# A change to a kernel

A Trainium2 kernel in raw Bass. Each change is traced through the code before it is run; then its result is given, and at the end why.

## The inputs

From the reference program:

~~~python
kernel_name = 'mk_seq_preln_d1_jaxref_r4_864439'
_drawn_inputs = setup_inputs
def setup_inputs(seed: int=0):
    np.random.seed(seed)
    _w = jnp.asarray
    def _L0_attn_setup():
        import jax, jax.numpy as jnp
        import numpy as np
        EPS = 1e-08
        def elu_feature_map(x):
            return jax.nn.elu(x) + 1.0
        key = jax.random.key(seed)
        ks = jax.random.split(key, 5)
        B, S, D = (2, 1024, 256)
        scale = 1.0 / np.sqrt(D).astype(np.float32)
        x = jax.random.normal(ks[0], (B, S, D), dtype=jnp.float32)
        Wq = jax.random.normal(ks[1], (D, D), dtype=jnp.float32) * scale
        Wk = jax.random.normal(ks[2], (D, D), dtype=jnp.float32) * scale
        Wv = jax.random.normal(ks[3], (D, D), dtype=jnp.float32) * scale
        Wo = jax.random.normal(ks[4], (D, D), dtype=jnp.float32) * scale
        return {'x': x, 'Wq': Wq, 'Wk': Wk, 'Wv': Wv, 'Wo': Wo}
    _L0_attn_in = _L0_attn_setup()
    def _L0_ffn_setup():
        import jax, jax.numpy as jnp
        import numpy as np
        E, H, I = (8, 256, 128)
        NG, TKG, TOPK = (4, 2, 4)
        SCALE = 2.5
        def _mlp(x, wg, wu, wd):
            return jax.nn.silu(x @ wg) * (x @ wu) @ wd
        key = jax.random.key(seed)
        ks = jax.random.split(key, 8)
        s = 0.02
        return {'hidden_states': jax.random.normal(ks[0], (32, 64, H), jnp.float32), 'gate_w': jax.random.normal(ks[1], (E, H), jnp.float32) * np.float32(np.sqrt(2.0 / H)), 'correction_bias': jnp.zeros((E,), jnp.float32), 'Wg': jax.random.normal(ks[2], (E, H, I), jnp.float32) * s, 'Wu': jax.random.normal(ks[3], (E, H, I), jnp.float32) * s, 'Wd': jax.random.normal(ks[4], (E, I, H), jnp.float32) * s, 'Wg_s': jax.random.normal(ks[5], (H, I), jnp.float32) * s, 'Wu_s': jax.random.normal(ks[6], (H, I), jnp.float32) * s, 'Wd_s': jax.random.normal(ks[7], (I, H), jnp.float32) * s}
    _L0_ffn_in = _L0_ffn_setup()
    _d = {'L0_attn_x': _L0_attn_in['x'], 'L0_attn_Wq': _L0_attn_in['Wq'], 'L0_attn_Wk': _L0_attn_in['Wk'], 'L0_attn_Wv': _L0_attn_in['Wv'], 'L0_attn_Wo': _L0_attn_in['Wo'], 'L0_ffn_gate_w': _L0_ffn_in['gate_w'], 'L0_ffn_correction_bias': _L0_ffn_in['correction_bias'], 'L0_ffn_Wg': _L0_ffn_in['Wg'], 'L0_ffn_Wu': _L0_ffn_in['Wu'], 'L0_ffn_Wd': _L0_ffn_in['Wd'], 'L0_ffn_Wg_s': _L0_ffn_in['Wg_s'], 'L0_ffn_Wu_s': _L0_ffn_in['Wu_s'], 'L0_ffn_Wd_s': _L0_ffn_in['Wd_s']}
    _x0 = _d['L0_attn_x']
    _d['L0_attn_x'] = jax.random.normal(jax.random.fold_in(jax.random.key(seed), 1), (16, 512, 256), dtype=_x0.dtype)
    del _x0
    return _d
def setup_inputs(seed=0):
    import zlib
    import numpy as np
    out = dict(_drawn_inputs(seed))
    spreads = {'L0_ffn_correction_bias': (0.0, 0.8)}
    factors = {'L0_attn_Wq': 4.311,
     'L0_ffn_gate_w': 4.889,
     'L0_ffn_Wg': 3.602,
     'L0_ffn_Wu': 3.56,
     'L0_ffn_Wd': 3.563,
     'L0_ffn_Wg_s': 4.876,
     'L0_ffn_Wu_s': 4.775,
     'L0_ffn_Wd_s': 4.799}
    for name, (base, spread) in spreads.items():
        noise = np.random.default_rng([zlib.crc32(name.encode()), seed]).standard_normal(out[name].shape)
        drawn = base * np.exp(spread * noise) if base else spread * noise
        out[name] = jnp.asarray(drawn.astype(out[name].dtype))
    for name, factor in factors.items():
        out[name] = (out[name] * factor).astype(out[name].dtype)
    return out
~~~

## The kernel

This version passes the check below. Parts that the changes do not touch are left out, as marked.

~~~python
import concourse.bass as bass
from concourse import mybir
from contextlib import ExitStack
import numpy as np
B, S, D = 16, 512, 256
H, DH = 16, 16
E, FF = 8, 128
GROUPS, TOP_GROUPS, TOP_K = 4, 2, 4
ROUTE_SCALE = 2.5
LN_EPS, ATT_EPS, ROUTE_EPS = 1e-5, 1e-8, 1e-20
P = 128
# ... lines 12 to 44 stand in the diff
def linear_attention_moe(nc, x, w_qkvo, w_gate_up, w_down, w_router, bias, consts, out):
    f32, f32r = mybir.dt.float32, mybir.dt.float32r
    ALU, ACT, AX = mybir.AluOpType, mybir.ActivationFunctionType, mybir.AxisListType
    ctx = ExitStack()
    with ctx:
        def sb(name, shape, dt=f32):
            return ctx.enter_context(nc.sbuf_tensor(name, shape, dt))
        def ps(name, shape):
            return ctx.enter_context(nc.psum_tensor(name, shape, f32))
        def sem(name):
            return ctx.enter_context(nc.semaphore(name))
        wa_hi, wa_lo = (sb(f"wa_{n}", [P, KC, 4 * D], f32r) for n in ("hi", "lo"))
        wg_hi, wg_lo = (sb(f"wg_{n}", [P, SLOTS, 2, KC, FF], f32r) for n in ("hi", "lo"))
        wd_hi, wd_lo = (sb(f"wd_{n}", [P, SLOTS, D], f32r) for n in ("hi", "lo"))
        wr_parts = sb("wr_parts", [P, KC, 2, E], f32r)
        wr_raw = sb("wr_raw", [P, KC, E])
        bias_sb = sb("bias_sb", [P, E])
# ... lines 62 to 102 stand in the diff
        w_rec = sb("w_rec", [P, SUBS])
# ... lines 104 to 113 stand in the diff
        x_v = x.rearrange("b (s p) d -> b p s d", p=P)
        out_v = out.rearrange("b (s p) d -> b p s d", p=P)
        staged = [sem(f"staged{i}") for i in range(2)]
# ... lines 117 to 123 stand in the diff
        turn_hi = sem("turn_hi")
        exp_done = sem("exp_done")
        relu_done = sem("relu_done")
# ... lines 127 to 134 stand in the diff
        cw_ready = sem("cw_ready")
        cw_stored = sem("cw_stored")
        cw_loaded = [sem(f"cw_loaded{i}") for i in range(CW)]
        cw_used = sem("cw_used")
# ... lines 139 to 145 left out
        chain_a, chain_e = sem("chain_a"), sem("chain_e")
        def wait(eng, s, value):
            if isinstance(value, int) and value <= 0:
                return
            eng.wait_ge(s, value)
        def wait_filled(eng, b, part):
            eng.wait_ge(filled, USES * b + USE[part] + 1)
        def wait_drained(eng, b, *parts, fill=None):
            need = [0, 0]
            for part in parts:
                n = USE[part]
                need[n % 2] = max(need[n % 2], n // 2 + 1)
            if fill:
                n = USE[fill]
                need[n % 2] = max(need[n % 2], n // 2)
            for j in range(2):
                if need[j] or (fill and USE[fill] % 2 == j):
                    wait(eng, drained[j], USES // 2 * b + need[j])
# ... lines 164 to 169 stand in the diff
                step(SCHEDULE, k * 2 + 1, k, 1)
                step(SCHEDULE, k * 2 + 2, k + 1, 0)
            step(EXPERTS, B - 1, (B - 1) // 2, 1)
        PIECES = []
# ... lines 174 to 181 left out
        for s in range(0, SLOTS, 4):
            n = min(4, SLOTS - s)
            PIECES.append((w_down[:, s * D:(s + n) * D], n * D,
# ... lines 185 to 190 stand in the diff
            def load_x(b):
                sp.dma_start(x_in[:, :, :], x_v[b] if isinstance(b, int) else
                             x_v[bass.ds(b, 1)].rearrange("a p s d -> p (a s) d")).then_inc(x_loaded, 16)
# ... lines 194 to 196 left out
            sp.dma_start(wr_raw[:, :, :], w_router).then_inc(small_in, 16)
            for n, (src, cols, _, _) in enumerate(PIECES):
                if n >= 2:
                    sp.wait_ge(split_lo, n - 1)
# ... lines 201 to 208 stand in the diff
                        load_cw(b, parity, i + CW)
                    elif name == "ln2_stats":
                        wait_drained(sp, a, ("wo", 1))
                        next_x(a)
                    elif name == "weights_turn":
                        wait_drained(sp, a, ("weights_turn", 0))
                        sp.dma_start(cw_dram[pa].rearrange("e (s p) -> (e s) p", p=P), cw_t[:, :])\
                            .then_inc(cw_stored, 16)
                    elif name == "result":
                        sp.wait_ge(y_drained, 2 * b + 2)
                        sp.dma_start(out_v[b] if isinstance(b, int) else
                                     out_v[bass.ds(b, 1)].rearrange("a p s d -> p (a s) d"),
                                     x_mid[parity][:, :, :]).then_inc(out_sent[parity], 16)
            def next_x(a):
                load_x((a + 1) % B)
            def load_cw(b, parity, e):
# ... lines 225 to 227 left out
                sp.dma_start(cw_all[:, e % CW, :], cw_dram[parity, e].partition_broadcast(P))\
                    .then_inc(cw_loaded[e % CW], 16)
            run(step, sp)
            sp.wait_ge(out_sent[0], 16 * (B // 2))
            sp.wait_ge(out_sent[1], 16 * (B // 2))
# ... lines 233 to 243 stand in the diff
                    if e == 0:
                        act.wait_ge(g_drained, 2 * SLOTS * b + 2)
                    else:
                        act.wait_ge(cw_used, E * b + e)
# ... lines 248 to 255 stand in the diff
                        nc.scalar.activation(et[:, i % ET, :], g_bank[2 * i % GB][:, :], ACT.Tanh,
                                             scale=0.5).then_inc(tanh_done, 1)
                    elif name == "split":
# ... lines 259 to 281 stand in the diff
                        nc.scalar.activation(expo[:, n % 2, :], expo[:, n % 2, :], ACT.Exp, scale=-1.0)\
# ... lines 283 to 286 left out
                    elif name == "q_split":
                        wait_drained(act, a, ("q", i))
                        for j in range(2):
                            nc.scalar.activation(q_hi[:, i, j, :], qf[:, i, :], ACT.Copy,
                                                 scale=cst[:, C_EO + j:C_EO + j + 1]).then_inc(q_hi_done, 1)
                    elif name == "k_turn":
                        wait_filled(act, a, part)
# ... lines 294 to 299 stand in the diff
                            .then_inc(expn_done, 1)
                    elif name == "weights_turn":
                        wait_filled(act, a, part)
                        wait(act, cw_stored, 16 * a)
                        nc.scalar.activation(cw_t[:, :], bank_of(part)[0:E * SUBS, 0:P], ACT.Copy)\
                            .then_inc(drained[USE[part] % 2], 1)
# ... lines 306 to 312 stand in the diff
                    if e == 0:
                        return
                    r = (e - 1) % CW
                    pool.wait_ge(cw_loaded[r], 16 * (E // CW * b + (e - 1) // CW + 1))
                    pool.wait_ge(g_drained, 2 * SLOTS * b + 2 * e + 2)
                    nc.gpsimd.tensor_tensor(et[:, e % ET, :], et[:, e % ET, :], cw_all[:, r, :], ALU.mult)\
                        .then_inc(cw_used, 1)
                def h_low(e):
                    pool.wait_ge(h_hi_done, SLOTS * b + e + 1)
                    nc.gpsimd.tensor_tensor(h_lo[:, e % HR, :], et[:, e % ET, :],
                                            h_hi[:, e % HR, :].bitcast(f32), ALU.subtract)\
                        .then_inc(h_lo_done, 1)
                for name, i in parts:
                    if name == "up":
# ... lines 327 to 355 stand in the diff
                    m0, m1, v0, v1 = (stats[:, :, j] for j in (1, 4, 2, 5))
                    nc.vector.tensor_tensor(m_sum[:, :], m0, m1, ALU.add)
                    nc.vector.tensor_tensor(m_dif[:, :], m0, m1, ALU.subtract)
                    link(nc.vector.tensor_tensor(v_sum[:, :], v0, v1, ALU.add))
                    nc.vector.tensor_scalar(mean[:, :], m_sum[:, :], 0.5, None, ALU.mult)
                    nc.vector.scalar_tensor_tensor(m_dif[:, :], m_dif[:, :], 0.25, m_dif[:, :],
                                                   ALU.mult, ALU.mult)
# ... lines 363 to 369 stand in the diff
                                                       rstd[:, s:s + 1], ALU.subtract, ALU.mult)
                    last.then_inc(norm_ready, 1)
                def beaten(values, n, cmp, eq, before, rank):
# ... lines 373 to 376 left out
                    link(nc.vector.tensor_tensor(cmp[:, :, :, 1, :], eq[:, :, :, :],
                                                 before.unsqueeze(1).broadcast_to([P, SUBS, n, n]),
                                                 ALU.mult))
# ... lines 380 to 387 stand in the diff
                                                       g_bank[2 * i % GB][:, :], ALU.add, ALU.mult)\
# ... lines 389 to 395 left out
                    elif name == "result":
                        dve.wait_ge(down_done, SLOTS * b + SLOTS)
                        for j in range(2):
                            xm = x_mid[parity][:, 2 * j:2 * j + 2, :]
# ... lines 400 to 417 stand in the diff
                    elif name in ("k", "q"):
                        n = 2 * i + (name == "q")
                        dve.wait_ge(exp_done, 4 * a + n + 1)
                        dst = kf if name == "k" else qf
# ... lines 422 to 428 left out
                    elif name == "q_split":
                        for j in range(2):
                            dve.wait_ge(q_hi_done, 4 * a + 2 * i + j + 1)
                            nc.vector.scalar_tensor_tensor(q_lo[:, i, j, :], qf[:, i, :],
                                                           cst[:, C_EO + j:C_EO + j + 1],
                                                           q_hi[:, i, j, :].bitcast(f32),
                                                           ALU.mult, ALU.subtract).then_inc(q_lo_done, 1)
# ... lines 436 to 467 stand in the diff
                            wait(dve, out_sent[pa], 16 * half_of(b, half, parity))
                        nc.vector.tensor_tensor(x_mid[pa][:, 2 * i:2 * i + 2, :],
# ... lines 470 to 478 left out
                    elif name == "route":
# ... lines 480 to 497 left out
                        link(nc.vector.reciprocal(w_rec[:, :], w_sum[:, :]))
                        nc.vector.scalar_tensor_tensor(cw[:, :, :].rearrange("p e s -> p s e"), w_sel[:, :, :],
# ... lines 500 to 507 stand in the diff
        @block.tensor
        def _(pe):
# ... lines 510 to 517 left out
            WA, WG, WD = (wa_hi, wa_lo), (wg_hi, wg_lo), (wd_hi, wd_lo)
            AT = (at_hi, at_lo)
            ALL = slice(None)
            def step(parts, b, half, parity):
                a, pa = b + 1, 1 - parity
                XT, XA = (xt_hi[parity], xt_lo[parity]), (xt_hi[pa], xt_lo[pa])
                for name, i in parts:
                    part = (name, i)
                    if name in BANKED:
                        bk = bank_of(part)
# ... lines 528 to 534 stand in the diff
                        for kc in range(KC):
                            last = product(g_bank[n % GB][:, :], cols(WG, ALL, i, n % 2, kc, ALL),
                                           cols(XT, ALL, kc, ALL), kc == 0, kc == KC - 1)
                        last.then_inc(g_filled, 1)
                    elif name == "down":
# ... lines 540 to 544 left out
                        for s in range(SUBS):
                            last = product(y_bank[s // 2][:, s % 2, :],
                                           (h_hi[:, i % HR, s * P:(s + 1) * P], h_lo[:, i % HR, s * P:(s + 1) * P]),
# ... lines 548 to 561 stand in the diff
                                                       norm[:, s, (i % 2) * P:(i % 2 + 1) * P], ident)
                        last.then_inc(filled, 1)
                    elif name in ("v", "wo"):
                        if name == "v":
                            wait_drained(pe, a, ("turn", 0), ("turn", 1), fill=part)
# ... lines 567 to 573 stand in the diff
                            for kc in range(KC):
                                last = product(bk[:, j * D:(j + 1) * D], cols(AT, ALL, kc, slice(s * P, (s + 1) * P)),
# ... lines 576 to 584 left out
                    elif name == "k_turn":
                        wait_drained(pe, a, ("k", i), fill=part)
                        for c in range(SUBS - 1):
                            last = nc.tensor.transpose(bk[:, c * P:(c + 1) * P], kf[:, i, c * P:(c + 1) * P], ident)
                        last.then_inc(filled, 1)
# ... lines 590 to 597 stand in the diff
                        wait_drained(pe, a, fill=part)
# ... lines 599 to 601 left out
                        for j in range(2):
                            cs = slice((c0 + j) * P, (c0 + j + 1) * P)
                            last = product(bk[:, j * 2 * P:(j + 1) * 2 * P].rearrange("p (h q) -> p h q", h=2),
                                           (k_hi[rows, m, cs], k_lo[rows, m, cs]),
# ... lines 606 to 633 stand in the diff
                            ss = slice(s * P, (s + 1) * P)
                            dst = bk[:, s * 2 * E:(s + 1) * 2 * E]
                            for kc in range(KC):
# ... lines 637 to 639 left out
                                last = nc.tensor.matmul(dst[:, 0:E], XA[1][:, kc, ss], wr_parts[:, kc, 0, :],
                                                        start=False, stop=(kc == KC - 1), skip_group_check=True)
                        last.then_inc(filled, 1)
                    elif name == "weights_turn":
                        wait_drained(pe, a, fill=part)
                        pe.wait_ge(cw_ready, a + 1)
# ... lines 646 to 671 stand in the diff
    from concourse.bass_utils import run_bass_kernel_spmd
    g = {k.removeprefix("L0_"): np.asarray(v) for k, v in inputs.items()}
    qkvo = np.concatenate([g["attn_" + n].T for n in ("Wq", "Wk", "Wv", "Wo")], axis=1)
    gate = np.concatenate([g["ffn_Wg_s"][None], g["ffn_Wg"]])
    up = np.concatenate([g["ffn_Wu_s"][None], g["ffn_Wu"]])
    down = np.concatenate([g["ffn_Wd_s"][None], g["ffn_Wd"]])
# ... lines 678 to 697 left out
~~~

## The check

Each version is built for the chip and then run in the instruction-level simulator with its race detector on. The run must end, and the outputs must be finite and agree with the reference within bounds. A version can fail by a data race, a semaphore race, a deadlock, NaN or inf, wrong values, a read of memory that it has not written, or a refusal by the build. The simulator fills memory that was never written with NaN and refuses most reads of bytes that still belong to an earlier tile.

## Change 1, to the kernel above

~~~diff
--- before.py
+++ after.py
@@ -12,33 +12,49 @@
 SUBS = S // P
 KC = D // P
 MH = P // DH
-VW = DH + 1
+PAIRS = H // 2
 PER_G = E // GROUPS
 SLOTS = E + 1
 ET, HR, CW, SM, GB = 3, 3, 4, 8, 3
-def score_parts(m, half):
-    out = [("state", m * SUBS + c) for c in (2 * half, 2 * half + 1) if c]
-    return out + [("scores", 4 * (2 * m + half) + g) for g in range(4)]
-def value_parts(m, half):
-    return [("values", 2 * m + half)]
+def scores(j, g):
+    return [("scores", 4 * j + g)]
+def values(j, g):
+    return [("values", 4 * j + g)]
+def states(m):
+    return [("state", m * SUBS + c) for c in range(1, SUBS)]
+def scores_and_values(j, between):
+    out = []
+    for g in range(4):
+        out += scores(j, g) + values(j - 1, g)
+        out += between.get(g, [])
+    return out
 SCHEDULE = (
-    [("ln1_stats", 0), ("gate", 0), ("up", 0), ("ln1_apply", 0), ("split", 0), ("gate", 1), ("up", 1),
-     ("turn", 0), ("turn", 1), ("split", 1), ("down", 0), ("gate", 2),
-     ("v", 0), ("k", 0), ("v", 1), ("q", 0), ("k_split", 0), ("up", 2), ("k_turn", 0),
-     ("q_split", 0), ("k", 1), ("split", 2), ("q", 1), ("down", 1), ("k_split", 1), ("q_split", 1), ("k_turn", 1)]
-    + score_parts(0, 0) + [("gate", 3)] + value_parts(0, 0) + [("up", 3)]
-    + score_parts(0, 1) + [("down", 2), ("split", 3)] + value_parts(0, 1) + [("gate", 4)]
-    + score_parts(1, 0) + [("up", 4)] + value_parts(1, 0) + [("split", 4), ("down", 3)]
-    + score_parts(1, 1) + [("gate", 5)] + value_parts(1, 1) + [("up", 5), ("down", 4), ("split", 5), ("gate", 6)]
-    + [("turn", 2), ("turn", 3), ("up", 6), ("down", 5), ("wo", 0), ("wo", 1), ("split", 6), ("ln2_stats", 0),
-       ("gate", 7), ("up", 7), ("ln2_apply", 0), ("split", 7), ("down", 6),
-       ("turn", 4), ("turn", 5), ("gate", 8), ("router", 0), ("up", 8), ("route", 0), ("split", 8),
-       ("down", 7), ("down", 8), ("weights_turn", 0), ("result", 0)]
+    [("gate", 0), ("up", 0), ("turn", 0), ("turn", 1), ("split", 0), ("gate", 1),
+     ("k", 0), ("q", 0), ("up", 1), ("k", 1), ("q", 1), ("k_split", 0), ("q_split", 0), ("split", 1),
+     ("down", 0), ("v", 0), ("v", 1), ("k_split", 1), ("q_split", 1), ("gate", 2),
+     ("k_turn", 0), ("k_turn", 1), ("cum", 0), ("cum", 1), ("up", 2)]
+    + states(0) + scores(0, 0) + scores(0, 1) + [("split", 2), ("down", 1)] + scores(0, 2) + scores(0, 3)
+    + [("gate", 3)]
+    + scores_and_values(1, {1: [("den_turn", 0)], 2: [("up", 3)], 3: [("den_turn", 1)]})
+    + [("inter", 0), ("split", 3), ("down", 2)] + states(1)
+    + scores(2, 0) + scores(2, 1) + [("gate", 4)]
+    + scores(2, 2) + values(1, 0) + values(1, 1) + scores(2, 3) + values(1, 2) + values(1, 3)
+    + [("inter", 1), ("up", 4), ("down", 3), ("split", 4)]
+    + scores_and_values(3, {0: [("spread", 0)], 1: [("gate", 5)], 3: [("up", 5)]})
+    + [("inter", 2), ("split", 5), ("down", 4)]
+    + values(3, 0) + values(3, 1) + values(3, 2) + values(3, 3)
+    + [("inter", 3), ("gate", 6), ("spread", 1), ("up", 6), ("split", 6), ("down", 5),
+       ("wo", 0), ("wo", 1), ("ln2_stats", 0),
+       ("gate", 7), ("up", 7), ("ln2_apply", 0), ("down", 6), ("split", 7),
+       ("turn", 2), ("turn", 3), ("ln1_stats", 0), ("ln1_apply", 0), ("gate", 8), ("router", 0), ("up", 8),
+       ("route", 0), ("down", 7), ("split", 8), ("down", 8), ("weights_turn", 0), ("result", 0)]
 )
 EXPERT_PARTS = ("gate", "up", "split", "down", "result")
+FIRST_NORM = [("ln1_stats", 0), ("ln1_apply", 0)]
 ATTENTION = [x for x in SCHEDULE if x[0] not in EXPERT_PARTS]
 EXPERTS = [x for x in SCHEDULE if x[0] in EXPERT_PARTS]
-BANKED = ("turn", "v", "k", "q", "k_turn", "state", "scores", "wo", "router", "weights_turn")
+BANKED = ("turn", "v", "k", "q", "k_turn", "state", "scores", "den_turn", "spread", "wo", "router",
+          "weights_turn")
 USE = {x: n for n, x in enumerate(x for x in SCHEDULE if x[0] in BANKED)}
 USES = len(USE)
 assert USES % 2 == 0
@@ -62,41 +78,46 @@
         cst = sb("cst", [P, CONST_COLS])
         ident = cst[:, C_IDENT:C_IDENT + P]
         causal = cst[:, C_CAUSAL:C_CAUSAL + P]
-        block_mask = cst[:, C_BLOCK:C_BLOCK + MH * VW]
+        block_mask = cst[:, C_BLOCK:C_BLOCK + P]
+        one = cst[:, C_ONE:C_ONE + 1]
         before_e = cst[:, C_TIE_E:C_TIE_E + E * E].rearrange("p (a b) -> p a b", a=E)
         before_g = cst[:, C_TIE_G:C_TIE_G + GROUPS * GROUPS].rearrange("p (a b) -> p a b", a=GROUPS)
         power = cst[:, C_POW:C_POW + SUBS]
         x_in = sb("x_in", [P, SUBS, D])
         x_mid = [sb(f"x_mid{i}", [P, SUBS, D]) for i in range(2)]
-        norm = sb("norm", [P, SUBS, D])
+        norm1 = sb("norm1", [P, SUBS, D])
         at_hi, at_lo = (sb(f"at_{n}", [P, KC, S], f32r) for n in ("hi", "lo"))
+        num_t = sb("num_t", [P, KC, S])
+        norm2 = num_t[:, :, :].rearrange("p k (a d) -> p (k a) d", d=D)
         xt_hi, xt_lo = ([sb(f"xt_{n}{i}", [P, KC, S], f32r) for i in range(2)] for n in ("hi", "lo"))
         kf, qf = sb("kf", [P, KC, S]), sb("qf", [P, KC, S])
         expo = sb("expo", [P, 2, S])
         k_hi, k_lo = (sb(f"k_{n}", [P, KC, S], f32r) for n in ("hi", "lo"))
         q_hi, q_lo = (sb(f"q_{n}", [P, KC, 2, S], f32r) for n in ("hi", "lo"))
         k_tok = sb("k_tok", [P, KC, SUBS - 1, P])
-        v_aug = sb("v_aug", [P, SUBS, H, VW])
+        v_win = sb("v_win", [P, SUBS, PAIRS, 3, DH])
         scores = sb("scores", [P, SM, 4, P])
-        stage = scores[:, :, :, :].rearrange("p (a s) h q -> p a (s h q)", a=2)
-        st = sb("st", [P, 2, MH * VW])
-        st_new = sb("st_new", [P, MH * VW])
-        den = sb("den", [P, 2, MH])
-        rden = sb("rden", [P, 2, MH])
+        st = sb("st", [P, SUBS - 1, P])
+        st_new = sb("st_new", [P, P])
+        den = sb("den", [P, SUBS, MH])
+        rden = sb("rden", [P, KC, SUBS, MH])
         stats = sb("stats", [P, SUBS, 6])
         m_sum, m_dif, v_sum, mean = (sb(n, [P, SUBS]) for n in ("m_sum", "m_dif", "v_sum", "mean"))
         veps = sb("veps", [P, SUBS])
         rstd = sb("rstd", [P, SUBS])
+        spare = num_t[:, :, :].rearrange("p k n -> p (k n)")
+        def compared(at, n):
+            c, q = at + SUBS * n * 2 * n, SUBS * n * n
+            return (spare[:, at:c].rearrange("p (s a t b) -> p s a t b", s=SUBS, a=n, t=2),
+                    spare[:, c:c + q].rearrange("p (s a b) -> p s a b", s=SUBS, a=n))
+        e_cmp, e_eq = compared(0, E)
+        g_cmp, g_eq = compared(3 * SUBS * E * E, GROUPS)
         logit = sb("logit", [P, SUBS, E])
         sig = sb("sig", [P, SUBS, E])
         sig_c = sb("sig_c", [P, SUBS, E])
         g_sum = sb("g_sum", [P, SUBS, GROUPS])
-        g_cmp = sb("g_cmp", [P, SUBS, GROUPS, 2, GROUPS])
-        g_eq = sb("g_eq", [P, SUBS, GROUPS, GROUPS])
         g_rank = sb("g_rank", [P, SUBS, GROUPS])
         choice = sb("choice", [P, SUBS, E])
-        e_cmp = sb("e_cmp", [P, SUBS, E, 2, E])
-        e_eq = sb("e_eq", [P, SUBS, E, E])
         e_rank = sb("e_rank", [P, SUBS, E])
         w_sel = sb("w_sel", [P, SUBS, E])
         w_sum = sb("w_sum", [P, SUBS])
@@ -104,10 +125,11 @@
         cw = sb("cw", [P, E, SUBS])
         cw_t = sb("cw_t", [E * SUBS, P])
         cw_all = sb("cw_all", [P, CW, S])
+        stage = cw_all[:, :, :].rearrange("p (a s) n -> p a (s n)", a=2)
         et = sb("et", [P, ET, S])
         h_hi, h_lo = (sb(f"h_{n}", [P, HR, S], f32r) for n in ("hi", "lo"))
         bank = [ps(f"bank{i}", [P, S]) for i in range(2)]
-        o_bank = ps("o_bank", [P, 2, MH * VW])
+        o_bank = ps("o_bank", [P, S])
         g_bank = [ps(f"g_bank{i}", [P, S]) for i in range(GB)]
         y_bank = [ps(f"y_bank{i}", [P, 2, D]) for i in range(2)]
         cw_dram = nc.dram_tensor("cw_dram", [2, E, S], f32, kind="Internal").ap()
@@ -117,7 +139,7 @@
         small_in = sem("small_in")
         split_hi = sem("split_hi")
         split_lo = sem("split_lo")
-        ones_set = sem("ones_set")
+        zeros_set = sem("zeros_set")
         x_loaded = sem("x_loaded")
         filled = sem("filled")
         drained = [sem(f"drained{i}") for i in range(2)]
@@ -127,8 +149,14 @@
         k_hi_done, k_lo_done = sem("k_hi_done"), sem("k_lo_done")
         q_hi_done, q_lo_done = sem("q_hi_done"), sem("q_lo_done")
         state_done = sem("state_done")
+        values_done = sem("values_done")
         o_filled = sem("o_filled")
-        heads_done = sem("heads_done")
+        num_done = sem("num_done")
+        cum_done = sem("cum_done")
+        qk_done = sem("qk_done")
+        rden_done = sem("rden_done")
+        rden_wide = sem("rden_wide")
+        att_hi_done, att_lo_done = sem("att_hi_done"), sem("att_lo_done")
         var_ready, rstd_ready = sem("var_ready"), sem("rstd_ready")
         norm_ready = sem("norm_ready")
         expn_done = sem("expn_done")
@@ -164,6 +192,7 @@
         def bank_of(part):
             return bank[USE[part] % 2]
         def run(step, eng):
+            step(FIRST_NORM, -2, -1, 0)
             step(ATTENTION, -1, -1, 1)
             step(SCHEDULE, 0, 0, 0)
             with eng.Fori(0, (B - 2) // 2) as k:
@@ -185,6 +214,10 @@
                            wd_hi[:, s:s + n].rearrange("p s n -> p (s n)"),
                            wd_lo[:, s:s + n].rearrange("p s n -> p (s n)")))
         NP = len(PIECES)
+        SPLIT_EVERY = 4
+        def piece_after(parts, t):
+            n = KC + t // SPLIT_EVERY
+            return n if parts is ATTENTION and t % SPLIT_EVERY == 0 and n <= NP else None
         block = ctx.enter_context(nc.Block())
         @block.sync
         def _(sp):
@@ -201,8 +234,10 @@
                 sp.dma_start(stage[:, n % 2, 0:cols], src).then_inc(staged[n % 2], 16)
             def step(parts, b, half, parity):
                 a, pa = b + 1, 1 - parity
-                if parts is not ATTENTION:
-                    for e in range(4):
+                if parts is EXPERTS or parts is SCHEDULE:
+                    if isinstance(b, int) and b == 0:
+                        sp.wait_ge(split_lo, NP)
+                    for e in range(CW):
                         load_cw(b, parity, e)
                 for name, i in parts:
                     if name == "down" and i < E - CW:
@@ -233,11 +268,16 @@
             sp.wait_ge(x_loaded, 16 * (B + 1))
         @block.scalar
         def _(act):
-            for n, (_, cols, hi, _) in enumerate(PIECES):
-                act.wait_ge(staged[n % 2], 16 * (n // 2 + 1))
-                nc.scalar.activation(hi, stage[:, n % 2, 0:cols], ACT.Copy).then_inc(split_hi, 1)
-            act.wait_ge(small_in, 48)
-            nc.scalar.activation(wr_parts[:, :, 0, :], wr_raw[:, :, :], ACT.Copy).then_inc(split_hi, 1)
+            def weights_high(n):
+                if n < NP:
+                    _, cols, hi, _ = PIECES[n]
+                    act.wait_ge(staged[n % 2], 16 * (n // 2 + 1))
+                    nc.scalar.activation(hi, stage[:, n % 2, 0:cols], ACT.Copy).then_inc(split_hi, 1)
+                else:
+                    act.wait_ge(small_in, 48)
+                    nc.scalar.activation(wr_parts[:, :, 0, :], wr_raw[:, :, :], ACT.Copy).then_inc(split_hi, 1)
+            for n in range(KC):
+                weights_high(n)
             def step(parts, b, half, parity):
                 a, pa = b + 1, 1 - parity
                 def h_high(e):
@@ -248,8 +288,10 @@
                     wait(act, down_done, SLOTS * b + e - HR + 1)
                     nc.scalar.activation(h_hi[:, e % HR, :], et[:, e % ET, :], ACT.Copy)\
                         .then_inc(h_hi_done, 1)
-                for name, i in parts:
+                for t, (name, i) in enumerate(parts):
                     part = (name, i)
+                    if piece_after(parts, t) is not None:
+                        weights_high(piece_after(parts, t))
                     if name == "gate":
                         act.wait_ge(g_filled, 2 * SLOTS * b + 2 * i + 1)
                         wait(act, h_lo_done, SLOTS * b + i - ET + 1)
@@ -259,23 +301,22 @@
                         h_high(i)
                     elif name == "turn":
                         wait_filled(act, a, part)
-                        dst = at_hi if i < 4 else xt_hi[pa]
+                        dst = at_hi if i < 2 else xt_hi[pa]
                         nc.scalar.activation(dst[:, i % 2, :], bank_of(part)[:, :], ACT.Copy)\
                             .then_inc(turn_hi, 1)
                     elif name == "v":
                         if i == 0:
-                            act.wait_ge(ones_set, 1)
+                            act.wait_ge(zeros_set, 1)
                         wait_filled(act, a, part)
-                        nc.scalar.activation(v_aug[:, 2 * i:2 * i + 2, :, 0:DH],
-                                             bank_of(part)[:, :].rearrange("p (s h d) -> p s h d", s=2, h=H),
+                        nc.scalar.activation(v_win[:, 2 * i:2 * i + 2, :, 0:3:2, :]
+                                             .rearrange("p s g t d -> p (s g) t d"),
+                                             bank_of(part)[:, :].rearrange("p (g t d) -> p g t d", t=2, d=DH),
                                              ACT.Copy).then_inc(drained[USE[part] % 2], 1)
                     elif name in ("k", "q"):
                         n = 2 * i + (name == "q")
                         wait_filled(act, a, part)
-                        if n >= 2:
+                        if i > 0:
                             wait_drained(act, a, (name, i - 1))
-                        else:
-                            wait(act, drained[USE[(name, 1)] % 2], USES // 2 * (a - 1) + USE[(name, 1)] // 2 + 1)
                         nc.scalar.activation(expo[:, n % 2, :], bank_of(part)[:, :], ACT.Relu, scale=-1.0)\
                             .then_inc(relu_done, 1)
                         act.wait_ge(relu_done, 4 * a + n + 1)
@@ -294,6 +335,17 @@
                         nc.scalar.activation(k_tok[:, i, :, :].rearrange("p c d -> p (c d)"),
                                              bank_of(part)[:, 0:(SUBS - 1) * P], ACT.Copy)\
                             .then_inc(drained[USE[part] % 2], 1)
+                    elif name == "den_turn":
+                        act.wait_ge(rden_done, 2 * a + i + 1)
+                        nc.scalar.activation(expo[:, i, :].rearrange("p (a d) -> p a d", d=DH),
+                                             rden[:, i, :, :].rearrange("p s h -> p (s h)").unsqueeze(2)
+                                             .broadcast_to([P, S // DH, DH]), ACT.Copy).then_inc(rden_wide, 1)
+                    elif name == "inter" and i % 2 == 1:
+                        act.wait_ge(o_filled, 2 * a + i // 2 + 1)
+                        nc.scalar.activation(num_t[:, i // 2, :], o_bank[:, :], ACT.Copy).then_inc(num_done, 1)
+                    elif name == "spread":
+                        wait_drained(act, a, part)
+                        nc.scalar.activation(at_hi[:, i, :], num_t[:, i, :], ACT.Copy).then_inc(att_hi_done, 1)
                     elif name == "route":
                         wait_drained(act, a, ("router", 0))
                         nc.scalar.activation(sig[:, :, :], logit[:, :, :], ACT.Exp, scale=-1.0)\
@@ -306,7 +358,7 @@
             run(step, act)
         @block.gpsimd
         def _(pool):
-            nc.gpsimd.memset(v_aug[:, :, :, DH:VW], 1.0).then_inc(ones_set, 1)
+            nc.gpsimd.memset(v_win[:, :, :, 1, :], 0.0).then_inc(zeros_set, 1)
             def step(parts, b, half, parity):
                 a = b + 1
                 def weigh(e):
@@ -327,29 +379,35 @@
                         weigh(i)
                     elif name == "split":
                         h_low(i)
+                    elif name == "cum":
+                        pool.wait_ge(cum_done, 2 * a + i + 1)
+                        nc.gpsimd.tensor_tensor(expo[:, i, :], expo[:, i, :], qf[:, i, :], ALU.mult)\
+                            .then_inc(qk_done, 1)
                     elif name in ("ln1_apply", "ln2_apply"):
-                        n = 2 * a + (name == "ln2_apply")
-                        pool.wait_ge(var_ready, n + 1)
+                        pool.wait_ge(var_ready, 2 * a + (3 if name == "ln1_apply" else 2))
                         nc.gpsimd.tensor_tensor(rstd[:, :], veps[:, :], power, ALU.pow)\
                             .then_inc(rstd_ready, 1)
             run(step, pool)
         @block.vector
         def _(dve):
-            for n, (_, cols, hi, lo) in enumerate(PIECES):
+            def weights_low(n):
                 dve.wait_ge(split_hi, n + 1)
-                nc.vector.tensor_tensor(lo, stage[:, n % 2, 0:cols], hi.bitcast(f32), ALU.subtract)\
-                    .then_inc(split_lo, 1)
-            dve.wait_ge(split_hi, NP + 1)
-            nc.vector.tensor_tensor(wr_parts[:, :, 1, :], wr_raw[:, :, :],
-                                    wr_parts[:, :, 0, :].bitcast(f32), ALU.subtract).then_inc(split_lo, 1)
+                if n < NP:
+                    _, cols, hi, lo = PIECES[n]
+                    nc.vector.tensor_tensor(lo, stage[:, n % 2, 0:cols], hi.bitcast(f32), ALU.subtract)\
+                        .then_inc(split_lo, 1)
+                else:
+                    nc.vector.tensor_tensor(wr_parts[:, :, 1, :], wr_raw[:, :, :],
+                                            wr_parts[:, :, 0, :].bitcast(f32), ALU.subtract).then_inc(split_lo, 1)
             def step(parts, b, half, parity):
                 a, pa = b + 1, 1 - parity
-                own = [0]
+                own = [0 if parts is FIRST_NORM else CHAIN_A * a + CHAIN_NORM]
                 def link(ins):
                     own[0] += 1
                     ins.then_inc(chain_a, 1)
-                    dve.wait_ge(chain_a, CHAIN_A * a + own[0])
-                def layernorm_stats(src):
+                    dve.wait_ge(chain_a, own[0])
+                def layernorm_stats(src, n):
+                    wait(dve, norm_ready, n - 1)
                     for s in range(SUBS):
                         last = nc.vector.bn_stats(stats[:, s, :], src[:, s, :])
                     link(last)
@@ -363,7 +421,7 @@
                     link(nc.vector.tensor_scalar(v_sum[:, :], v_sum[:, :], 1.0 / D, LN_EPS, ALU.mult, ALU.add))
                     nc.vector.tensor_tensor(veps[:, :], m_dif[:, :], v_sum[:, :], ALU.add)\
                         .then_inc(var_ready, 1)
-                def layernorm_apply(src, n):
+                def layernorm_apply(src, norm, n):
                     dve.wait_ge(rstd_ready, n)
                     for s in range(SUBS):
                         last = nc.vector.tensor_scalar(norm[:, s, :], src[:, s, :], mean[:, s:s + 1],
@@ -380,8 +438,13 @@
                     link(nc.vector.tensor_reduce(rank[:, :, :],
                                                  cmp[:, :, :, :, :].rearrange("p s a t b -> p (s a) (t b)"),
                                                  AX.X, ALU.add))
-                for name, i in parts:
+                if parts is ATTENTION:
+                    for n in range(KC):
+                        weights_low(n)
+                for t, (name, i) in enumerate(parts):
                     part = (name, i)
+                    if piece_after(parts, t) is not None:
+                        weights_low(piece_after(parts, t))
                     if name == "gate":
                         dve.wait_ge(tanh_done, SLOTS * b + i + 1)
                         nc.vector.scalar_tensor_tensor(et[:, i % ET, :], et[:, i % ET, :], 1.0,
@@ -400,18 +463,18 @@
                             nc.vector.tensor_tensor(xm, xm, y_bank[j][:, :, :], ALU.add)\
                                 .then_inc(y_drained, 1)
                     elif name == "ln1_stats":
-                        dve.wait_ge(x_loaded, 16 * a + 16)
-                        layernorm_stats(x_in)
+                        dve.wait_ge(x_loaded, 16 * a + 32)
+                        layernorm_stats(x_in, 2 * a + 3)
                     elif name == "ln1_apply":
-                        layernorm_apply(x_in, 2 * a + 1)
+                        layernorm_apply(x_in, norm1, 2 * a + 3)
                     elif name == "ln2_stats":
                         wait_drained(dve, a, ("wo", 0), ("wo", 1))
-                        layernorm_stats(x_mid[pa])
+                        layernorm_stats(x_mid[pa], 2 * a + 2)
                     elif name == "ln2_apply":
-                        layernorm_apply(x_mid[pa], 2 * a + 2)
+                        layernorm_apply(x_mid[pa], norm2, 2 * a + 2)
                     elif name == "turn":
-                        dve.wait_ge(turn_hi, 6 * a + i + 1)
-                        dst, hi = (at_lo, at_hi) if i < 4 else (xt_lo[pa], xt_hi[pa])
+                        dve.wait_ge(turn_hi, 4 * a + i + 1)
+                        dst, hi = (at_lo, at_hi) if i < 2 else (xt_lo[pa], xt_hi[pa])
                         nc.vector.tensor_tensor(dst[:, i % 2, :], bank_of(part)[:, :],
                                                 hi[:, i % 2, :].bitcast(f32), ALU.subtract)\
                             .then_inc(drained[USE[part] % 2], 1)
@@ -436,32 +499,43 @@
                     elif name == "state":
                         c = i % SUBS
                         wait_filled(dve, a, part)
-                        dst = st[:, 1, :] if c == 1 else st_new[:, :]
+                        dst = st[:, 0, :] if c == 1 else st_new[:, :]
                         if c > 1:
                             wait(dve, state_done, 4 * a + 2 * (i // SUBS) + c - 2)
-                        nc.vector.tensor_tensor(dst, bank_of(part)[:, 0:MH * VW], block_mask, ALU.mult)\
+                        nc.vector.tensor_tensor(dst, bank_of(part)[:, 0:P], block_mask, ALU.mult)\
                             .then_inc(drained[USE[part] % 2], 1)
                         if c > 1:
                             wait_drained(dve, a, part)
-                            nc.vector.tensor_tensor(st[:, c % 2, :], st[:, (c - 1) % 2, :], st_new[:, :],
+                            nc.vector.tensor_tensor(st[:, c - 1, :], st[:, c - 2, :], st_new[:, :],
                                                     ALU.add).then_inc(state_done, 1)
+                    elif name == "cum":
+                        wait_drained(dve, a, ("k", 1), ("q", 1))
+                        nc.vector.tensor_tensor_scan(expo[:, i, :], one.broadcast_to([P, S]), kf[:, i, :], 0.0,
+                                                     ALU.mult, ALU.add).then_inc(cum_done, 1)
                     elif name == "scores":
                         wait_filled(dve, a, part)
-                        wait(dve, o_filled, 4 * a + (i - SM) // 4 + 1)
+                        wait(dve, values_done, 16 * a + i - SM + 1)
                         nc.vector.tensor_tensor(scores[:, i % SM, :, :],
                                                 bank_of(part)[:, :].rearrange("p (h q) -> p h q", h=4),
                                                 causal.unsqueeze(1).broadcast_to([P, 4, P]), ALU.mult)\
                             .then_inc(drained[USE[part] % 2], 1)
-                    elif name == "values":
-                        m, c = i // 2, 2 * (i % 2)
-                        o = o_bank[:, :, :].rearrange("p c (h d) -> p c h d", h=MH)
-                        dve.wait_ge(o_filled, 4 * a + i + 1)
-                        link(nc.vector.tensor_scalar(den[:, :, :], o[:, :, :, DH], ATT_EPS, None, ALU.add))
-                        link(nc.vector.reciprocal(rden[:, :, :], den[:, :, :]))
-                        nc.vector.tensor_tensor(
-                            norm[:, c:c + 2, m * P:(m + 1) * P].rearrange("p c (h d) -> p c h d", h=MH),
-                            o[:, :, :, 0:DH], rden[:, :, :].unsqueeze(3).broadcast_to([P, 2, MH, DH]),
-                            ALU.mult).then_inc(heads_done, 1)
+                    elif name == "den_turn":
+                        wait_filled(dve, a, part)
+                        nc.vector.tensor_reduce(den[:, :, :].rearrange("p s h -> p (s h)"),
+                                                bank_of(part)[:, :].rearrange("p (a d) -> p a d", d=DH),
+                                                AX.X, ALU.add).then_inc(drained[USE[part] % 2], 1)
+                        wait_drained(dve, a, part)
+                        link(nc.vector.tensor_scalar(den[:, :, :], den[:, :, :], ATT_EPS, None, ALU.add))
+                        nc.vector.reciprocal(rden[:, i, :, :], den[:, :, :]).then_inc(rden_done, 1)
+                        dve.wait_ge(rden_done, 2 * a + i + 1)
+                    elif name == "spread":
+                        wait_filled(dve, a, part)
+                        dve.wait_ge(num_done, 2 * a + i + 1)
+                        nc.vector.tensor_tensor(num_t[:, i, :], num_t[:, i, :], bank_of(part)[:, :], ALU.mult)\
+                            .then_inc(drained[USE[part] % 2], 1)
+                        dve.wait_ge(att_hi_done, 2 * a + i + 1)
+                        nc.vector.tensor_tensor(at_lo[:, i, :], num_t[:, i, :], at_hi[:, i, :].bitcast(f32),
+                                                ALU.subtract).then_inc(att_lo_done, 1)
                     elif name == "wo":
                         wait_filled(dve, a, part)
                         if i == 0:
@@ -500,8 +574,8 @@
                                                        ROUTE_SCALE,
                                                        w_rec[:, :].unsqueeze(2).broadcast_to([P, SUBS, E]),
                                                        ALU.mult, ALU.mult).then_inc(cw_ready, 1)
-                if parts is not EXPERTS:
-                    assert own[0] == CHAIN_A, own[0]
+                if isinstance(a, int) and "route" in dict(parts):
+                    assert own[0] == CHAIN_A * (a + 1) + CHAIN_NORM
             def half_of(b, half, parity):
                 return half + 1 if parity == 1 else half
             run(step, dve)
@@ -528,7 +602,7 @@
                     if name in ("gate", "up"):
                         n = 2 * i + (name == "up")
                         if i == 0 and name == "gate":
-                            wait_drained(pe, b, ("turn", 5))
+                            wait_drained(pe, b, ("turn", 3))
                         wait(pe, g_drained, 2 * SLOTS * b + n - GB + 1)
                         if isinstance(b, int) and b == 0:
                             pe.wait_ge(split_lo, KC + i // 2 + 1)
@@ -548,14 +622,11 @@
                                            cols(WD, ALL, i, ALL), i == 0 and s % 2 == 0, i == SLOTS - 1, shared=True)
                         last.then_inc(down_done, 1)
                     elif name == "turn":
-                        if i == 0:
-                            if isinstance(a, int) and a == 0:
-                                pe.wait_ge(small_in, 48)
-                            pe.wait_ge(norm_ready, 2 * a + 1)
-                        elif i in (2, 3):
-                            pe.wait_ge(heads_done, 4 * a + 4)
-                        elif i == 4:
-                            pe.wait_ge(norm_ready, 2 * a + 2)
+                        norm = norm1 if i < 2 else norm2
+                        if isinstance(a, int) and a == 0 and i == 0:
+                            pe.wait_ge(small_in, 48)
+                        if i % 2 == 0:
+                            pe.wait_ge(norm_ready, 2 * a + i // 2 + 1)
                         wait_drained(pe, a, fill=part)
                         for s in range(SUBS):
                             last = nc.tensor.transpose(bk[:, s * P:(s + 1) * P],
@@ -567,7 +638,8 @@
                             if isinstance(a, int) and a == 0:
                                 pe.wait_ge(split_lo, KC)
                         else:
-                            wait_drained(pe, a, ("turn", 2), ("turn", 3), fill=part)
+                            wait_drained(pe, a, fill=part)
+                            pe.wait_ge(att_lo_done, 2 * a + 2)
                         w0 = 2 * D if name == "v" else 3 * D
                         for j in range(2):
                             s = 2 * i + j
@@ -590,8 +662,8 @@
                     elif name == "state":
                         m, c = i // SUBS, i % SUBS
                         wait_drained(pe, a, ("k_turn", m), ("v", (c - 1) // 2), fill=part)
-                        nc.tensor.matmul(bk[:, 0:MH * VW], k_tok[:, m, c - 1, :],
-                                         v_aug[:, c - 1, m * MH:(m + 1) * MH, :].rearrange("p h d -> p (h d)"),
+                        nc.tensor.matmul(bk[:, 0:P].rearrange("p (g t d) -> p g t d", t=2, d=DH),
+                                         k_tok[:, m, c - 1, :], v_win[:, c - 1, m * 4:(m + 1) * 4, 0:3:2, :],
                                          start=True, stop=True).then_inc(filled, 1)
                     elif name == "scores":
                         m, c0, g = i // 8, 2 * (i // 4 % 2), i % 4
@@ -606,28 +678,45 @@
                                            (q_hi[rows, m, :, cs], q_lo[rows, m, :, cs]), True, True)
                         last.then_inc(filled, 1)
                     elif name == "values":
+                        j, g = i // 4, i % 4
+                        m = j // 2
+                        wait_drained(pe, a, ("scores", i), ("v", j % 2))
+                        if j % 2 == 0:
+                            wait(pe, num_done, 2 * a + m)
+                        for c in (2 * (j % 2), 2 * (j % 2) + 1):
+                            for h in range(2):
+                                last = nc.tensor.matmul(
+                                    o_bank[32 * g:32 * g + 32, c * P:(c + 1) * P],
+                                    v_win[:, c, 4 * m + g, h:h + 2, :].rearrange("p t d -> p (t d)"),
+                                    scores[:, i % SM, 2 * (c % 2) + h, :],
+                                    start=(c == 0 and h == 0), stop=False, skip_group_check=True)
+                        last.then_inc(values_done, 1)
+                    elif name == "inter":
                         m = i // 2
-                        wait(pe, heads_done, 4 * a + i)
-                        for c in (2 * (i % 2), 2 * (i % 2) + 1):
-                            r = c % 2
+                        for c in ((1,), (2, 3))[i % 2]:
                             if c == 1:
                                 wait_drained(pe, a, ("state", m * SUBS + 1))
-                            elif c > 1:
+                            else:
                                 pe.wait_ge(state_done, 4 * a + 2 * m + c - 1)
-                            if c:
-                                nc.tensor.matmul(o_bank[:, r, :], qf[:, m, c * P:(c + 1) * P], st[:, c % 2, :],
-                                                 start=(r == 0), stop=False, skip_group_check=True)
-                            for h in range(MH):
-                                n = 4 * i + h // 2
-                                if r == 0 and h % 2 == 0:
-                                    wait_drained(pe, a, ("scores", n), ("v", c // 2))
-                                last = nc.tensor.matmul(o_bank[:, r, h * VW:(h + 1) * VW],
-                                                        scores[:, n % SM, 2 * r + h % 2, :],
-                                                        v_aug[:, c, m * MH + h, :], start=(c == 0 and h == 0),
-                                                        stop=True, skip_group_check=True)
-                        last.then_inc(o_filled, 1)
+                            last = nc.tensor.matmul(o_bank[:, c * P:(c + 1) * P], st[:, c - 1, :],
+                                                    qf[:, m, c * P:(c + 1) * P], start=False, stop=True,
+                                                    skip_group_check=True)
+                        if i % 2 == 1:
+                            last.then_inc(o_filled, 1)
+                    elif name == "den_turn":
+                        wait_drained(pe, a, fill=part)
+                        pe.wait_ge(qk_done, 2 * a + i + 1)
+                        for s in range(SUBS):
+                            last = nc.tensor.transpose(bk[:, s * P:(s + 1) * P], expo[:, i, s * P:(s + 1) * P], ident)
+                        last.then_inc(filled, 1)
+                    elif name == "spread":
+                        wait_drained(pe, a, fill=part)
+                        pe.wait_ge(rden_wide, 2 * a + i + 1)
+                        for s in range(SUBS):
+                            last = nc.tensor.transpose(bk[:, s * P:(s + 1) * P], expo[:, i, s * P:(s + 1) * P], ident)
+                        last.then_inc(filled, 1)
                     elif name == "router":
-                        wait_drained(pe, a, ("turn", 4), ("turn", 5), fill=part)
+                        wait_drained(pe, a, ("turn", 2), ("turn", 3), fill=part)
                         if isinstance(a, int) and a == 0:
                             pe.wait_ge(split_lo, NP + 1)
                         for s in range(SUBS):
@@ -646,26 +735,29 @@
                         nc.tensor.transpose(bk[0:E * SUBS, 0:P], cw[:, :, :].rearrange("p e s -> p (e s)"), ident)\
                             .then_inc(filled, 1)
             run(step, pe)
-CHAIN_A = 30
+CHAIN_NORM = 3
+CHAIN_A = 2 * CHAIN_NORM + 2 + 16
 C_IDENT = 0
 C_CAUSAL = C_IDENT + P
 C_BLOCK = C_CAUSAL + P
-C_EO = C_BLOCK + MH * VW
+C_EO = C_BLOCK + P
 C_TIE_E = C_EO + 2
 C_TIE_G = C_TIE_E + E * E
 C_POW = C_TIE_G + GROUPS * GROUPS
-CONST_COLS = C_POW + SUBS
+C_ONE = C_POW + SUBS
+CONST_COLS = C_ONE + 1
 def constants():
     c = np.zeros((P, CONST_COLS), np.float32)
     p = np.arange(P)
     c[:, C_IDENT:C_IDENT + P] = np.eye(P)
     c[:, C_CAUSAL:C_CAUSAL + P] = p[None, :] >= p[:, None]
-    c[:, C_BLOCK:C_BLOCK + MH * VW] = (p[:, None] // DH) == (np.arange(MH * VW)[None, :] // VW)
+    c[:, C_BLOCK:C_BLOCK + P] = (p[:, None] // DH) == (p[None, :] // DH)
     c[:, C_EO] = (p // DH) % 2 == 0
     c[:, C_EO + 1] = (p // DH) % 2 == 1
     for at, n in ((C_TIE_E, E), (C_TIE_G, GROUPS)):
         c[:, at:at + n * n] = (np.arange(n)[None, :] < np.arange(n)[:, None]).reshape(-1)
     c[:, C_POW:C_POW + SUBS] = -0.5
+    c[:, C_ONE] = 1.0
     return c
 def kernel(**inputs):
     import concourse.bacc as bacc
~~~

### Trace

1. Diff inventory, in order.
- Constants and SCHEDULE: `VW` goes and `PAIRS` comes. "v" moves behind the "k" and "q" parts. "ln1_stats" and "ln1_apply" move late, behind "turn" 3. `FIRST_NORM`, "cum", "den_turn", "inter" and "spread" are added.
- Buffers: `norm` becomes `norm1`, plus `norm2` over `num_t`. The route scratch also goes over `num_t`, and `stage` over `cw_all`. `v_win`, `st`, `den`, `rden` and `o_bank` are reshaped.
- Semaphores: `zeros_set`, `values_done`, `num_done`, `cum_done`, `qk_done`, `rden_done`, `rden_wide`, `att_hi_done` and `att_lo_done` are new. `heads_done` goes.
- `run` begins with `step(FIRST_NORM, -2, -1, 0)`, and `piece_after` interleaves the weight splits with ATTENTION.
- sync: `load_cw` is issued behind `split_lo` >= NP. scalar, gpsimd, vector and tensor get matching branches.
- `CHAIN_A` and the constants table change, and `C_ONE` is appended.

2. Scratch aliasing. `spare` holds 2*512 = 1024 values. `e_cmp` takes 4*8*2*8 = 512 and `e_eq` 256, up to 768 = 3*SUBS*E*E. `g_cmp` takes 128 and `g_eq` 64, ending at 960, so it fits. `norm2` is [P,4,256] over the same bytes. Its readers are "turn" 2 and 3, and DVE drains both before "route". An earlier user is ACT's copy into `at_hi`, and DVE passes `att_hi_done` before "ln2_apply".

3. Chain counts. `layernorm_stats` links three times: bn_stats, the first `v_sum` and the scaled `v_sum`. The old total was 6 + 4*2 + 16 = 30. The new one has 6 + 2 + 16 = 24. FIRST_NORM starts at 0 and ends at 3. The a=0 step starts at 24*0+3 and ends at 27, which the assert demands. The a=1 step starts at 27. This agrees.

4. Norm counts. For a=-1, "ln1_apply" has n = 1. For a=0, ln2 has n = 2 and the next ln1 has n = 3. Pool waits for `var_ready` 1, 2, 3 in the same order. PE "turn" 0 waits for `norm_ready` 2a+1 = 1, and "turn" 2 for 2. For a=15, `norm_ready` 31 and 32 are met.

5. x counts. `x_loaded` reaches 16 for x 0. At a=0 the reload follows the drain of "wo" 1 and gives 32, and "ln1_stats" waits for 16*0+32. At a=15 it is 272 = 16*(B+1). In FIRST_NORM the wait is for 16*(-1)+32 = 16. This is consistent.

6. Operands of the early norm. Question: is everything it reads loaded? The pool branch runs `pool.wait_ge(var_ready, 1)` and then `tensor_tensor(rstd, veps, power, ALU.pow)`. `power` is `cst[:, C_POW:C_POW + SUBS]`, filled by a DMA. The sync block's visible `wr_raw` load increments `small_in`, and both PE and ACT wait for 48 before touching constants or `wr_raw`. So three small loads feed `small_in`, `cst` surely among them; its own load line is left out.

7. Who orders pool behind that DMA? Every pool line is printed: the memset, `weigh`, `h_low`, "cum" and this branch. None waits for `small_in`. The `var_ready` increment comes from DVE, whose earlier waits in FIRST_NORM are `x_loaded` >= 16 and its own `chain_a` values. ACT and PE do nothing in FIRST_NORM that DVE waits for. ACT's `act.wait_ge(small_in, 48)` now sits in `weights_high(NP)`, reached within ATTENTION.

8. Did the removed block supply the order? Before, DVE opened with all pieces and `dve.wait_ge(split_hi, NP + 1)`. That last increment follows ACT's `small_in` 48. So `var_ready` implied that the constants had landed. The diff moves this wait to `piece_after`, t=32 in ATTENTION if NP is 10, well after FIRST_NORM. The path is gone.

9. Could the x load's completion stand in for it? The Trainium skill's DMA page says that completion is not FIFO per issuing engine and that only the full semaphore count shows that all data landed. The x load is a separate DMA with its own semaphore, issued ahead of the constant load, so `x_loaded` says nothing about `cst`. The write of `cst` and Pool's read of `power` are unordered. In time the constants, about 470 floats per partition, probably land while x loads and bn_stats runs, so the value would likely be right. The missing order remains.

10. PE "k" 0 now precedes "v" 0. The visible "v" branch holds the waits for "turn" 0, "turn" 1 and `split_lo` KC. The "k"/"q" branch is left out. With only `fill`, USE of ("k", 0) is 2, so it would wait for `drained[0]` >= 1 and would not cover "turn" 1. Whether that branch has more waits cannot be told. It would add a second race of the same kind.

11. Staging over `cw_all`. At b=0 sync waits for `split_lo` NP before `load_cw`, which closes the overlap with the last stage reads. ATTENTION has more than 40 parts, so t up to 32 covers n up to 10. No cycle appears: DVE's wait for `split_hi` n+1 has ACT's same piece at the same t.

12. PSUM `o_bank`. The first "values" of each row group starts with `start=(c == 0 and h == 0)` on partitions 32g to 32g+31, a separate quadrant per g, so the clears stay apart. The h=1 write adds on set bits, and later columns find clear bits and overwrite. "inter" then adds over columns 128 to 511, bits set. ACT reads after `o_filled`, and the next start waits for `num_done` 2a+m. The layout closes.

13. "cum" and "den_turn". DVE scans `kf` into `expo` after the "k" 1 and "q" 1 drains, pool multiplies after `cum_done`, and PE transposes after `qk_done`. ACT overwrites `expo` after `rden_done`, which follows the filled "den_turn". Next a, ACT's Relu on `expo` follows "spread", whose drains ACT waited for. "k" 0 has no explicit wait, but `wait_drained(act, a, ("spread", i))` precedes it on ACT.

14. Weighing. Counts, aliases and PSUM clears hold. The certain fault is Pool's first `ALU.pow` reading `power` with no path from the constant DMA, met at the kernel's very start. The possible "k" fault comes later and is of the same class. A read of memory not yet written would need late constants, less likely than the detector's report. The forecast is a data race.

Verdict before the run: it fails with a data race (chance of passing: 7 in 100).

### Result

The version failed with a data race.

~~~text
RaceCondition: Single-core race (core 0)
READ(cst) without proper synchronization with prior op WRITE(cst) that updates small_in to 16, but this READ only waited on small_in >= 0. The prior op is SDMA packets on HWDGE queue of SP (qSPDynamicHW) engines 0,1,2,3,4,5,6,7,8,9,10,11,12,13,14,15 (#1 on engine 0).
Prior Instruction I-53 :  SP DMACopy out=[dt.float32@cst_set:[[471, 128], [1, 471]]] in=[dt.float32@in_consts_set:[[471, 128], [1, 471]]] queue=qSPDynamicHW mode=Copy oob_is_err=True cce_op=AluOpType.bypass single_packet=False ant_dge_precooked=True  update:S[small_in]+=16
Current Instruction I-993 :  PL TensorTensor wait:S[var_ready]>=1 out=[dt.float32@rstd_set:[[4, 128], [1, 4]]] in=[dt.float32@veps_set:[[4, 128], [1, 4]], dt.float32@cst_set+466:[[471, 128], [1, 4]]] op=AluOpType.pow  update:S[rstd_ready]++1
~~~

## Trying a fix

Steps 6 to 9 found it: I-993 reads `cst` at 466 after `var_ready` >= 1 only, while I-53 raises `small_in`. Pool needs `small_in` >= 48. Step 10's likely gap at "k" 0 is closed too, and `states(1)` must follow "inter" 1, which still reads `st` of m=0.

~~~diff
--- before.py
+++ after.py
@@ -37,8 +37,8 @@
     + [("gate", 3)]
     + scores_and_values(1, {1: [("den_turn", 0)], 2: [("up", 3)], 3: [("den_turn", 1)]})
-    + [("inter", 0), ("split", 3), ("down", 2)] + states(1)
+    + [("inter", 0), ("split", 3), ("down", 2)]
     + scores(2, 0) + scores(2, 1) + [("gate", 4)]
     + scores(2, 2) + values(1, 0) + values(1, 1) + scores(2, 3) + values(1, 2) + values(1, 3)
-    + [("inter", 1), ("up", 4), ("down", 3), ("split", 4)]
+    + [("inter", 1), ("up", 4), ("down", 3), ("split", 4)] + states(1)
     + scores_and_values(3, {0: [("spread", 0)], 1: [("gate", 5)], 3: [("up", 5)]})
     + [("inter", 2), ("split", 5), ("down", 4)]
@@ -360,4 +360,5 @@
         def _(pool):
             nc.gpsimd.memset(v_win[:, :, :, 1, :], 0.0).then_inc(zeros_set, 1)
+            pool.wait_ge(small_in, 48)
             def step(parts, b, half, parity):
                 a = b + 1
@@ -600,4 +601,8 @@
                     if name in BANKED:
                         bk = bank_of(part)
+                    if part == ("k", 0):
+                        wait_drained(pe, a, ("turn", 0), ("turn", 1))
+                        if isinstance(a, int) and a == 0:
+                            pe.wait_ge(split_lo, KC)
                     if name in ("gate", "up"):
                         n = 2 * i + (name == "up")
~~~

All three small loads finish before Pool's first pow, and none depends on Pool. "inter" 1 multiplies by `st[:, 1]` and `st[:, 2]` of m=0; DVE had replaced them with m=1, a hidden wrong value, and the move keeps them. USES stays even and "inter" 2 still follows. The shifted bank parity is handled by USE. The left-out lines and any further hidden fault remain the risk. Chance of passing: 77 in 100.

The patched version passed the check.

The run confirms that `pool.wait_ge(small_in, 48)` closes the reported read and that the patched version's values agree with the reference. It tested no hunk alone, so the part of the `states(1)` move is argued from the code, and it was not run on a chip. The patch cures. The waits at `("k", 0)` rest on left-out lines and may only add order. Calling the small loads "three" is inferred from 48. A DVE wait for `small_in` ahead of the norm would also do.

## Why change 1 failed

The rule that decides the case: only a full semaphore count, reached by the reader directly or through a chain of waits, shows that a DMA's data has landed, and the count of another DMA issued ahead of it does not. It comes from the Trainium skill's page on DMA. Before the change, DVE's opening wait for `split_hi` at NP + 1, behind ACT's `act.wait_ge(small_in, 48)`, carried that count to Pool.

The second fault has another rule: a buffer without an index for the head group may be refilled only behind the last reader of the old group. `st` has no m. In the failing schedule PE reaches `("inter", 1)` after `scores(2, 3)`, whose bank wait puts it behind DVE's `states(1)`. The wait for `state_done` is a minimum that the m=0 increments already meet, so it neither holds DVE back nor notices the newer contents. Columns 128 to 255 take slot 0 in "inter" 0 in time; columns 256 to 511 take the wrong group's states.

A chip is exposed to both: Pool could raise to a stale exponent if the load is late, and the state values are wrong whatever the timing (not run).

The trace in hindsight. The forecast was right. Steps 6 to 9 decided it. Step 6 has a false clause: "both PE and ACT wait for 48 before touching constants". ACT's own wait sits in `weights_high(NP)`, about t=32, while `("q_split", 0)`, at t=7 of ATTENTION, already reads `cst[:, C_EO + j:...]`; ACT is covered only indirectly, through PE's wait at "turn" 0.

The trace missed the second fault. Its step 12 let "inter" add over columns 128 to 511 without asking whose states `st` held by then. The patched version passes with `states(1)` behind `("inter", 1)`; the failing order itself was never run past the first race.

Step 10's doubt stays open: the branch is left out, and the patched version adds the waits without showing that they were missing. Steps 6 and 8 leaned on left-out lines for the loads and for NP, and step 9's timing was a guess.

To carry over. When start-up work is interleaved and a stage is moved ahead of it, list each constant that stage reads on every engine and find its path from the load's full semaphore count. When a buffer is reused per head group, check that the last reader precedes the next group's writer in the new schedule, and that a wait or a chain of waits (or, on one engine, an explicit drain) carries that order.
